# A change to a kernel

A Trainium2 kernel in Tile for eight cores. Each change is traced through the code before it is run; then its result is given, and at the end why.

## The reference

~~~python
import numpy as np
import jax
import jax.numpy as jnp
def _softmax(x, axis=-1):
    return jax.nn.softmax(x, axis=axis)
def _gelu(x):
    return jax.nn.gelu(x, approximate=True)
def _silu(x):
    return jax.nn.silu(x)
def _sigmoid(x):
    return jax.nn.sigmoid(x)
def _layernorm(x, axis=-1, eps=1e-05):
    m = jnp.mean(x, axis=axis, keepdims=True)
    v = jnp.var(x, axis=axis, keepdims=True)
    return (x - m) / jnp.sqrt(v + eps)
def _scatter_add(tgt, idx, src, axis=0):
    return tgt.at[idx].add(src)
def _segment_sum(src, seg, n):
    return jax.ops.segment_sum(src, seg, n)
kernel_name = 'mk_macaron_d1_jaxref_r8_df53ac'
def setup_float32(seed: int=0):
    np.random.seed(seed)
    _w = jnp.asarray
    def _L0_attn_setup():
        import jax, jax.numpy as jnp
        import numpy as np
        B, T, D, H = (64, 64, 128, 128)
        key = jax.random.key(0)
        k1, k2, k3 = jax.random.split(key, 3)
        scale = 0.02
        return {'x': jax.random.normal(k1, (B, T, D), dtype=jnp.float32), 'Wi': jax.random.normal(k2, (H, D), dtype=jnp.float32) * scale, 'bi': jnp.zeros((H,), dtype=jnp.float32), 'Wh': jax.random.normal(k3, (H, H), dtype=jnp.float32) * scale, 'bh': jnp.zeros((H,), dtype=jnp.float32)}
    _L0_attn_in = _L0_attn_setup()
    def _L0_ffn_setup():
        import jax, jax.numpy as jnp
        import numpy as np
        B, T, D, E = (4, 128, 128, 8)
        HD = 4 * D
        key = jax.random.key(0)
        k1, k2, k3, k4 = jax.random.split(key, 4)
        std = 0.5 * D ** (-0.5)
        bound = 3.0 ** 0.5 * std
        x = jax.random.normal(k1, (B, T, D), dtype=jnp.float32)
        router_w = jax.random.normal(k2, (E, D), dtype=jnp.float32) * 0.02
        expert_fc = jax.random.uniform(k3, (E, D, HD), dtype=jnp.float32, minval=-bound, maxval=bound)
        expert_proj = jax.random.normal(k4, (E, D, HD), dtype=jnp.float32) * 0.02
        return {'x': x, 'router_w': router_w, 'expert_fc': expert_fc, 'expert_proj': expert_proj}
    _L0_ffn_in = _L0_ffn_setup()
    _d = {'L0_attn_x': _L0_attn_in['x'], 'L0_attn_Wi': _L0_attn_in['Wi'], 'L0_attn_bi': _L0_attn_in['bi'], 'L0_attn_Wh': _L0_attn_in['Wh'], 'L0_attn_bh': _L0_attn_in['bh'], 'L0_ffn_router_w': _L0_ffn_in['router_w'], 'L0_ffn_expert_fc': _L0_ffn_in['expert_fc'], 'L0_ffn_expert_proj': _L0_ffn_in['expert_proj']}
    _x0 = _d['L0_attn_x']
    _d['L0_attn_x'] = jax.random.normal(jax.random.fold_in(jax.random.key(0), 1), (16, 512, 128), dtype=_x0.dtype)
    del _x0
    return _d
def reference_float32(L0_attn_x, L0_attn_Wi, L0_attn_bi, L0_attn_Wh, L0_attn_bh, L0_ffn_router_w, L0_ffn_expert_fc, L0_ffn_expert_proj):
    def _L0_attn_ref(x, Wi, bi, Wh, bh):
        import jax, jax.numpy as jnp
        import numpy as np
        B, T, D, H = (64, 64, 128, 128)
        xi = jnp.einsum('btd,hd->bth', x, Wi) + bi
        def step(h, xt):
            h_new = jnp.tanh(xt + h @ Wh.T + bh)
            return (h_new, h_new)
        h0 = jnp.zeros((x.shape[0], Wh.shape[0]), dtype=x.dtype)
        _, hs = jax.lax.scan(step, h0, jnp.swapaxes(xi, 0, 1))
        return jnp.swapaxes(hs, 0, 1)
    def _L0_ffn_ref(x, router_w, expert_fc, expert_proj):
        import jax, jax.numpy as jnp
        import numpy as np
        B, T, D, E = (4, 128, 128, 8)
        HD = 4 * D
        logits = jnp.einsum('btd,ed->bte', x, router_w)
        probs = jax.nn.softmax(logits, axis=-1)
        expert_ids = jnp.argmax(probs, axis=-1)
        mask = jax.nn.one_hot(expert_ids, E, dtype=x.dtype)
        h = jnp.einsum('btd,edh->ebth', x, expert_fc)
        h = jnp.square(jax.nn.relu(h))
        out_e = jnp.einsum('ebth,edh->ebtd', h, expert_proj)
        output = jnp.einsum('ebtd,bte->btd', out_e, mask)
        return output
    x = L0_attn_x
    x = x + 0.5 * _L0_ffn_ref(_layernorm(x, axis=-1), L0_ffn_router_w, L0_ffn_expert_fc, L0_ffn_expert_proj)
    x = x + _L0_attn_ref(_layernorm(x, axis=-1), L0_attn_Wi, L0_attn_bi, L0_attn_Wh, L0_attn_bh)
    x = x + 0.5 * _L0_ffn_ref(_layernorm(x, axis=-1), L0_ffn_router_w, L0_ffn_expert_fc, L0_ffn_expert_proj)
    return x
_drawn_inputs = setup_float32
def setup_float32(seed=0):
    import zlib
    import numpy as np
    out = dict(_drawn_inputs(seed))
    spreads = {'L0_attn_bi': (0.0, 0.1), 'L0_attn_bh': (0.0, 0.1)}
    factors = {}
    for name, (base, spread) in spreads.items():
        noise = np.random.default_rng([zlib.crc32(name.encode()), seed]).standard_normal(out[name].shape)
        drawn = base * np.exp(spread * noise) if base else spread * noise
        out[name] = jnp.asarray(drawn.astype(out[name].dtype))
    for name, factor in factors.items():
        out[name] = (out[name] * factor).astype(out[name].dtype)
    return out
def setup_inputs():
    return {k: jnp.asarray(v).astype(jnp.bfloat16) for k, v in setup_float32(0).items()}
def reference(**inputs):
    out = reference_float32(**{k: v.astype(jnp.float32) for k, v in inputs.items()})
    return jax.tree.map(lambda v: v.astype(jnp.bfloat16), out)
~~~

## The kernel

This version passes the check below.

~~~python
import numpy as np
import ml_dtypes
import concourse.bass as bass
import concourse.tile as tile
from concourse import mybir
from concourse.replica_groups import PhysicalAddress, get_dma_mask_from_physical, logical_to_physical_core_id
F32 = mybir.dt.float32
F16 = mybir.dt.float16
BF = mybir.dt.bfloat16
A = mybir.AluOpType
ACT = mybir.ActivationFunctionType
X = mybir.AxisListType.X
ENG = mybir.EngineType
E = 8
CAP = 64
SWEEPS = 4
LIMITS = (0.5, 0.5, 0.6 ** 8, CAP, 2048.5)
LEAD = 2.0
def input_shard_spec():
    return {"L0_attn_x": (("core_a", "core_b", "hbm"), None, None)}
def _consts():
    bf = ml_dtypes.bfloat16
    p = np.arange(128)
    u = []
    u.append(np.eye(128).astype(bf).view(np.uint16))
    u.append((p[:, None] < p[None, :]).astype(bf).view(np.uint16))
    u.append(np.eye(128).astype(np.float16).view(np.uint16))
    u.append(np.tile((np.arange(32) % 8 * 64)[None], (128, 1)).astype(bf).view(np.uint16))
    u.append((np.arange(8)[None] * 64 + p[:, None] % 64).astype(np.float16).view(np.uint16))
    return np.ascontiguousarray(np.concatenate(u, axis=1)).view(bf)
def pe(n, k=1):
    return k * (n * 0.000513 + 0.003)
def act(n, ap=0):
    return 0.05 + n * 0.000834 + 0.093 * ap
def dve(n, speed=1, ptr=0):
    return 0.066 + n / (960.0 * speed) + 0.06 * ptr
class Order:
    LAT = {"P": 0.2, "A": 0.14, "V": 0.15, "G": 0.15, "D": 0.0, "Q": 1.5, "X": 0.0}
    def __init__(self, banks):
        self.ops, self.last_w, self.last_r = [], {}, {}
        self.banks = banks
        self.users = {}
        self.bank = {}
    def op(self, eng, cost, fn, r=(), w=(), bonus=0.0):
        alts = eng if isinstance(eng, tuple) else ((eng, cost),)
        i = len(self.ops)
        deps = set()
        for k in r:
            deps.update(self.last_w.get(k, ()))
        for k in w:
            deps.update(self.last_w.get(k, ()))
            deps.update(self.last_r.get(k, ()))
        for k in r:
            self.last_r.setdefault(k, []).append(i)
        for k in w:
            self.last_w[k], self.last_r[k] = [i], []
        tiles = []
        for k in list(r) + list(w):
            if isinstance(k, tuple) and k[0] in self.banks:
                u = k[:2]
                if u not in tiles:
                    tiles.append(u)
                if i not in self.users.setdefault(u, []):
                    self.users[u].append(i)
        deps.discard(i)
        self.ops.append([alts, fn, deps, tiles, bonus])
        return i
    def run(self):
        n = len(self.ops)
        succ = [[] for _ in range(n)]
        for i, o in enumerate(self.ops):
            for d in o[2]:
                succ[d].append(i)
        cp = [0.0] * n
        for i in range(n - 1, -1, -1):
            alts = self.ops[i][0]
            c = min(a[1] for a in alts)
            lat = self.LAT[alts[0][0]]
            cp[i] = c + max([cp[s] + lat for s in succ[i]], default=0.0)
        prio = [cp[i] + self.ops[i][4] for i in range(n)]
        free = {e: 0.0 for e in "PAVGQ"}
        end, who = [None] * n, [None] * n
        slot_user = {c: [None] * k for c, k in self.banks.items()}
        todo = set(range(n))
        order = []
        def slot_for(u):
            if u in self.bank:
                return self.bank[u], 0.0
            best = None
            for s, v in enumerate(slot_user[u[0]]):
                if v is None:
                    t = 0.0
                elif any(end[i] is None for i in self.users[v]):
                    continue
                else:
                    t = max(end[i] for i in self.users[v]) + 0.15
                if best is None or t < best[1]:
                    best = (s, t)
            return best
        while todo:
            cand = []
            for i in todo:
                alts, fn, deps, tiles, _ = self.ops[i]
                if any(end[d] is None for d in deps):
                    continue
                t0, ok = 0.0, True
                for u in tiles:
                    b = slot_for(u)
                    if b is None:
                        ok = False
                        break
                    t0 = max(t0, b[1])
                if not ok:
                    continue
                for e, c in alts:
                    if e == "D":
                        cand.append((c, c, i, e, c))
                        continue
                    t = t0
                    for d in deps:
                        lat = 0.0 if (who[d] == e and e in "PA") else 2.0 if e == "Q" else self.LAT[who[d]]
                        t = max(t, end[d] + lat)
                    s = max(t, free.get(e, 0.0))
                    cand.append((s, s + c, i, e, c))
            assert cand, "no operation can be scheduled"
            best = {}
            for s, f, i, e, c in cand:
                if i not in best or f < best[i][1]:
                    best[i] = (s, f, i, e, c)
            cand = list(best.values())
            m = min(c[0] for c in cand)
            pick = max((c for c in cand if c[0] <= m + 0.05), key=lambda c: prio[c[2]])
            if pick[3] != "D":
                urgent = [c for c in cand if c[3] == pick[3] and c[0] < pick[0] + 0.25 and prio[c[2]] > prio[pick[2]] + 1.0]
                if urgent:
                    pick = max(urgent, key=lambda c: prio[c[2]])
            s, f, i, e, c = pick
            for u in self.ops[i][3]:
                if u not in self.bank:
                    self.bank[u] = slot_for(u)[0]
                    slot_user[u[0]][self.bank[u]] = u
            if e == "X":
                for k in "PAVG":
                    free[k] = max(free[k], s) + c
            elif e != "D":
                free[e] = f
            end[i], who[i] = f, e
            todo.remove(i)
            order.append((s, len(order), i, e))
            self.sched = order
            self.fin = end
        order.sort()
        return [(self.ops[i][1], e) for s, _, i, e in order], max(end)
def kernel(tc: tile.TileContext, ins: dict, outs: list) -> None:
    nc = tc.nc
    V, G, S, T = nc.vector, nc.gpsimd, nc.scalar, nc.tensor
    xin = ins["L0_attn_x"].rearrange("b (p j) d -> b p (j d)", j=4)
    Wi, Wh = ins["L0_attn_Wi"], ins["L0_attn_Wh"]
    bi, bh = ins["L0_attn_bi"], ins["L0_attn_bh"]
    rw, fc, pj = ins["L0_ffn_router_w"], ins["L0_ffn_expert_fc"], ins["L0_ffn_expert_proj"]
    out = outs[0]
    ctab = _consts()
    NC = ctab.shape[1]
    cdram = nc.inline_tensor(ctab, name="ctab")
    O = Order({"h": 2, "y": 2, "b": 2, "o": 1})
    slow = []
    bufs = {}
    def op(eng, cost, fn, r=(), w=(), bonus=0.0):
        if slow:
            fn(eng[0][0] if isinstance(eng, tuple) else eng)
        else:
            O.op(eng, cost, fn, r=r, w=w, bonus=bonus)
    with tc.sbuf_pool(name="sb", bufs=1) as sb, tc.psum_pool(name="ps", bufs=1) as ps:
        def buf(shape, dt, name):
            return sb.tile(shape, dt, name="s" + name if slow else name)
        phys = {c: [ps.tile([128, 512], F32, name=f"p{c}{k}") for k in range(2)] for c in "hyb"}
        os_ = ps.tile([128, 1024], F32, name="os")
        def P32(u):
            return phys[u[0]][O.bank.setdefault(u, len(O.bank) % 2)]
        def copy(e, out_, in_):
            if e == "A":
                S.copy(out=out_, in_=in_)
            else:
                V.tensor_copy(out=out_, in_=in_)
        def P16(u):
            return P32(u)[:, 0:256].bitcast(BF)
        def small(b, k):
            o_ = 256 + 512 * b + 32 * k
            return os_[:, o_:o_ + 32]
        chk = os_[:, 416:512]
        xs_ = [buf([128, 4, 128], BF, f"x{b}") for b in range(2)]
        xTs = [buf([128, 512], BF, f"xT{b}") for b in range(2)]
        xtr = ins["L0_attn_x"]
        rwn = buf([128, 8], BF, "rwn")
        cst = buf([128, NC], BF, "cst")
        fcn = [buf([128, 2, 512], BF, f"fcn{q}") for q in range(4)]
        pjT = [buf([128, 4, 4, 128], BF, f"pjT{q}") for q in range(2)]
        WiTn = buf([128, 128], BF, "WiTn")
        WhTn = buf([128, 128], BF, "WhTn")
        bias2 = buf([128, 2], BF, "bias2")
        nc.sync.dma_start_transpose(out=xTs[0][:].unsqueeze(1), in_=xtr[0])
        S.dma_start(out=rwn[:], in_=rw.rearrange("e d -> d e"))
        S.dma_start(out=cst[:], in_=cdram[:])
        S.dma_start(out=xs_[0][:].rearrange("p j d -> p (j d)"), in_=xin[0])
        for q in range(2):
            nc.sync.dma_start(out=fcn[q][:], in_=fc[2 * q:2 * q + 2].rearrange("e d h -> d e h"))
        nc.sync.dma_start_transpose(out=xTs[1][:].unsqueeze(1), in_=xtr[1])
        nc.sync.dma_start(out=xs_[1][:].rearrange("p j d -> p (j d)"), in_=xin[1])
        for q in range(2, 4):
            nc.sync.dma_start(out=fcn[q][:], in_=fc[2 * q:2 * q + 2].rearrange("e d h -> d e h"))
        for q in range(2):
            nc.sync.dma_start_transpose(out=pjT[q][:].rearrange("p c e d -> p c (e d)"),
                                        in_=pj[4 * q:4 * q + 4].rearrange("e d h -> (e d) h"))
        nc.sync.dma_start_transpose(out=WiTn[:].unsqueeze(1), in_=Wi[:, :])
        nc.sync.dma_start_transpose(out=WhTn[:].unsqueeze(1), in_=Wh[:, :])
        nc.sync.dma_start(out=bias2[:, 0:1], in_=bi[:].unsqueeze(1))
        nc.sync.dma_start(out=bias2[:, 1:2], in_=bh[:].unsqueeze(1))
        arrive = {"xT0": 2.7, "rwn": 2.9, "cst": 3.6, "fcn0": 4.3, "x0": 4.7, "fcn1": 5.4, "x1": 5.9, "xT1": 6.3,
                  "fcn2": 7.1, "fcn3": 8.0, "pjT0": 9.8, "pjT1": 11.9, "WiTn": 12.3, "WhTn": 13.4, "bias2": 7.2}
        for k, t in arrive.items():
            op("D", t, lambda e: None, w=[k])
        ident, upper = cst[:, 0:128], cst[:, 128:256]
        identh = cst[:, 256:384].bitcast(F16)
        base = cst[:, 384:416]
        pid8 = cst[:, 416:424].bitcast(F16)
        wz = buf([128, 512], BF, "wz")
        iot = buf([128, 512], F16, "iot")
        code = buf([128, E, 256], F16, "code")
        ones = buf([128, 128], BF, "ones")
        mhalf = buf([128, 4], F32, "mhalf")
        lim = buf([128, 5], F32, "lim")
        bad = buf([128, 3], BF, "bad")
        hit = buf([128, 5], F32, "hit")
        flag = buf([128, 1], mybir.dt.int32, "flag")
        s1 = buf([128, 128], BF, "s1")
        s2 = buf([128, 128], F32, "s2")
        sq8 = buf([128, 1], F32, "sq8")
        cen = buf([128, 128], BF, "cen")
        H = [[buf([128, 514], BF, f"H{b}{i}") for i in range(3)] for b in range(2)]
        rwc = buf([128, 8], F32, "rwc")
        mean = buf([128, 128], BF, "mean")
        rwT = buf([128, 16], BF, "rwT")
        fcs = buf([128, E, 512], BF, "fcs")
        bias = buf([128, 1], F32, "bias")
        wT = buf([128, 128], BF, "wT")
        WiT, WhT = wT[:], WhTn[:]
        op("V", 0.3, lambda e: V.memset(wz[:], 0.0), w=["wz"], bonus=99)
        op("A", 1.4, lambda e: S.activation(out=wz[:, 0:4], in_=wz[:, 4:8], func=ACT.Tanh), r=["wz"], w=["tables"], bonus=99)
        for k in range(18):
            op("P", 0.22, lambda e: T.matmul(os_[:, 0:256], lhsT=wz[:, 8:136], rhs=wz[:, 136:392], start=True, stop=True),
               r=["wz"], w=[("o", -1)], bonus=20)
        def pool_consts(e):
            G.iota(iot[:], pattern=[[1, 512]], base=0, channel_multiplier=0, allow_small_or_imprecise_dtypes=True)
            G.memset(ones[:], 1.0)
            G.memset(mean[:], 1.0 / 128)
            G.memset(mhalf[:], -0.5)
            for k, v in enumerate(LIMITS):
                G.memset(lim[:, k:k + 1], v)
            for hb in H[0] + H[1]:
                G.memset(hb[:, 0:2], 0.0)
        op("G", 0.9, pool_consts, w=["iot", "ones", "mean", "mhalf", "hz", "lim"], bonus=99)
        op("G", 1.9, lambda e: G.tensor_copy(out=code[:], in_=pid8.unsqueeze(2).to_broadcast([128, E, 256])),
           r=["cst"], w=["code"])
        op("P", 0.05, lambda e: T.matmul(small(0, 4)[:, 0:8], lhsT=mean[:], rhs=rwn[:], start=True, stop=True),
           r=["mean", "rwn"], w=["sm04"])
        op("V", 0.08, lambda e: V.tensor_tensor(out=rwc[:], in0=rwn[:], in1=small(0, 4)[:, 0:8], op=A.subtract),
           r=["sm04", "rwn"], w=["rwc"])
        op("V", 0.07, lambda e: V.tensor_copy(out=rwT[:, 0:8], in_=rwc[:]), r=["rwc"], w=["rwT"])
        op("V", 0.08, lambda e: V.tensor_tensor(out=rwT[:, 8:16], in0=rwc[:], in1=rwT[:, 0:8], op=A.subtract),
           r=["rwc", "rwT"], w=["rwT"])
        op("V", 0.1, lambda e: V.tensor_scalar(out=cen[:], in0=ident, scalar1=1.0 / 128, scalar2=None, op0=A.subtract),
           r=["cst"], w=["cen"])
        for e_ in range(E):
            u = ("h", f"fc{e_}")
            op("P", pe(512) * 1.5, lambda e, u=u, x=e_: T.matmul(P32(u)[:], lhsT=cen[:], rhs=fcn[x // 2][:, x % 2, :],
                                                                 start=True, stop=True),
               r=["cen", f"fcn{e_ // 2}"], w=[u])
            def ev(e, u=u, x=e_):
                if e == "A":
                    S.copy(out=fcs[:, x, :], in_=P32(u)[:])
                else:
                    V.tensor_copy(out=fcs[:, x, :], in_=P32(u)[:])
            op((("A", act(512)), ("V", dve(512))), 0, ev, r=[u], w=[("fcs", e_)])
        op("V", 0.07, lambda e: V.tensor_tensor(out=bias[:], in0=bias2[:, 0:1], in1=bias2[:, 1:2], op=A.add),
           r=["bias2"], w=["bias"])
        u = ("b", "wT")
        op("P", pe(128), lambda e, u=u: T.matmul(P32(u)[:, 0:128], lhsT=cen[:], rhs=WiTn[:], start=True, stop=True),
           r=["cen", "WiTn"], w=[u])
        op("A", act(128), lambda e, u=u: S.copy(out=wT[:], in_=P32(u)[:, 0:128]), r=[u], w=["wT"])
        u1, u2 = ("b", "n1"), ("b", "n2")
        op("P", pe(128), lambda e: T.matmul(P32(u1)[:, 0:128], lhsT=WhTn[:], rhs=WhTn[:], start=True, stop=True),
           r=["WhTn"], w=[u1], bonus=-30)
        op("A", act(128), lambda e: S.copy(out=s1[:], in_=P32(u1)[:, 0:128]), r=[u1], w=["s1"], bonus=-30)
        op("P", pe(128), lambda e: T.matmul(P32(u2)[:, 0:128], lhsT=s1[:], rhs=s1[:], start=True, stop=True),
           r=["s1"], w=[u2], bonus=-30)
        op("A", act(128) + 0.1, lambda e: S.activation(out=s2[:], in_=P32(u2)[:, 0:128], func=ACT.Square,
                                                       accum_out=sq8[:]), r=[u2], w=["sq8"], bonus=-30)
        op("G", 0.1, lambda e: G.tensor_copy(out=bad[:, 2:3], in_=sq8[:]), r=["sq8"], w=["bad2"], bonus=-30)
        def stats(src, kr, b, n, bon, times):
            st = buf([128, 4, 6], F32, f"st{n}{b}")
            mv = buf([128, 4, 2], F32, f"mv{n}{b}")
            ve = buf([128, 4], F32, f"ve{n}{b}")
            for j in range(4):
                op("V", 0.202, lambda e, j=j: V.bn_stats(out=st[:, j, :], in_=src[:, j, :]), r=[kr(j)], w=[("st", n, b, j)],
                   bonus=bon)
            def ag(e):
                for j in range(4):
                    V.bn_aggr(out=mv[:, j, :], in_=st[:, j, :])
            op("V", 0.35, ag, r=[("st", n, b, j) for j in range(4)], w=[("mv", n, b)], bonus=bon)
            op("V", 0.07, lambda e: V.tensor_scalar(out=ve[:], in0=mv[:, :, 1], scalar1=1e-5, scalar2=times, op0=A.add,
                                                     op1=A.mult),
               r=[("mv", n, b)], w=[("ve", n, b)], bonus=bon)
            return ve, ("ve", n, b)
        kept = {}
        def exact_ffn(src, lg, b, n, into=None):
            mx = buf([128, 4], F32, f"mx{n}{b}")
            c8 = buf([128, 8], F32, f"c8{n}{b}")
            oh = buf([128, 4, 8], F32, f"oh{n}{b}")
            r2 = buf([128, 4], F32, f"r2{n}{b}")
            sT = buf([128, 512], BF, f"sT{n}{b}")
            hT = buf([128, 4, 512], BF, f"hT{n}{b}")
            acc = buf([128, 4, 128], F32, f"acc{n}{b}")
            def wide(v):
                return v[:].unsqueeze(2).to_broadcast([128, 4, 8])
            G.iota(c8[:], pattern=[[-1, 8]], base=8, channel_multiplier=0, allow_small_or_imprecise_dtypes=True)
            V.tensor_reduce(out=mx[:], in_=lg, axis=X, op=A.max)
            V.tensor_tensor(out=oh[:], in0=lg, in1=wide(mx), op=A.is_ge)
            V.tensor_tensor(out=oh[:], in0=oh[:], in1=c8[:].unsqueeze(1).to_broadcast([128, 4, 8]), op=A.mult)
            V.tensor_reduce(out=mx[:], in_=oh[:], axis=X, op=A.max)
            V.tensor_tensor(out=oh[:], in0=oh[:], in1=wide(mx), op=A.is_equal)
            ve, _ = stats(src, lambda j: None, b, n, 0.0, 2.0)
            V.reciprocal(out=r2[:], in_=ve[:])
            V.tensor_tensor(out=oh[:], in0=oh[:], in1=wide(r2), op=A.mult)
            z = ("b", f"sT{n}{b}")
            for j in range(4):
                T.transpose(P16(z)[:, j * 128:(j + 1) * 128], src[:, j, :], ident)
            S.copy(out=sT[:], in_=P16(z))
            V.tensor_copy(out=acc[:], in_=src)
            for x in range(E):
                for c in range(4):
                    u = phys["h"][c % 2]
                    T.matmul(u[:], lhsT=fcs[:, x, c * 128:(c + 1) * 128], rhs=sT[:], start=True, stop=True)
                    S.activation(out=hT[:, c, :], in_=u[:], func=ACT.Relu)
                    V.tensor_tensor(out=hT[:, c, :], in0=hT[:, c, :], in1=hT[:, c, :], op=A.mult)
                u = phys["y"][x % 2]
                for j in range(4):
                    jj = slice(j * 128, (j + 1) * 128)
                    for c in range(4):
                        T.matmul(u[:, jj], lhsT=hT[:, c, jj], rhs=pjT[x // 4][:, c, x % 4, :], start=(c == 0), stop=(c == 3))
                    V.scalar_tensor_tensor(out=acc[:, j, :], in0=u[:, jj], scalar=oh[:, j, x:x + 1], in1=acc[:, j, :],
                                           op0=A.mult, op1=A.add)
            if into is None:
                into = buf([128, 4, 128], BF, f"res{n}{b}")[:]
            V.tensor_copy(out=into, in_=acc[:])
            return into
        def ffn(src, kr, lg, klg, b, n, bon):
            def K(*a):
                return a + (n, b)
            def o_(*a, **k):
                return op(*a, bonus=bon, **k)
            mx = buf([128, 4], F32, f"mx{n}{b}")
            oh = buf([128, 4, 8], BF, f"oh{n}{b}")
            sl = buf([128, 4, 8], F32, f"sl{n}{b}")
            slot = buf([128, 4], F32, f"slot{n}{b}")
            r2 = buf([128, 4], F32, f"r2{n}{b}")
            o_("V", 0.1, lambda e: V.tensor_reduce(out=mx[:], in_=lg, axis=X, op=A.max), r=[klg], w=[K("mx")])
            o_("V", 0.1, lambda e: V.tensor_tensor(out=oh[:], in0=lg, in1=mx[:].unsqueeze(2).to_broadcast([128, 4, 8]),
                                                   op=A.is_ge), r=[klg, K("mx")], w=[K("oh")])
            pos = small(b, 1)
            def rank(e):
                oh2 = oh[:].rearrange("p j e -> p (j e)")
                T.matmul(pos[:, 0:16], lhsT=ident, rhs=base[:, 0:16], start=True, stop=False)
                T.matmul(pos[:, 0:16], lhsT=upper, rhs=oh2[:, 0:16], start=False, stop=True)
                T.matmul(pos[:, 16:32], lhsT=ident, rhs=base[:, 16:32], start=True, stop=False)
                T.matmul(pos[:, 16:32], lhsT=upper, rhs=oh2[:, 16:32], start=False, stop=False)
                T.matmul(pos[:, 16:32], lhsT=ones[:], rhs=oh2[:, 0:16], start=False, stop=True)
            o_("P", 0.12, rank, r=["cst", "ones", K("oh")], w=[("pos", b)])
            kept[n, b] = r2
            cnt = chk[:, 32 * b + 16 * (n == "b"):][:, 0:16]
            def count(e):
                oh2 = oh[:].rearrange("p j e -> p (j e)")
                T.matmul(cnt, lhsT=ones[:], rhs=oh2[:, 0:16], start=True, stop=False)
                T.matmul(cnt, lhsT=ones[:], rhs=oh2[:, 16:32], start=False, stop=True)
            op("P", 0.05, count, r=["ones", K("oh")], w=[("cnt", n, b)], bonus=-30 if n == "a" else bon)
            o_("V", 0.1, lambda e: V.tensor_tensor(out=sl[:], in0=pos.rearrange("p (b e) -> p b e", e=8), in1=oh[:],
                                                   op=A.mult), r=[("pos", b), K("oh")], w=[K("sl")])
            o_("V", 0.1, lambda e: V.tensor_reduce(out=slot[:], in_=sl[:], axis=X, op=A.add), r=[K("sl")], w=[K("slot")])
            yield
            Pm = buf([128, 4, 512], BF, f"P{n}{b}")
            xsT = buf([128, E, 2, CAP], BF, f"xsT{n}{b}")
            for g in range(2):
                u = ("b", f"xs{n}{b}{g}")
                for t in range(2):
                    j = 2 * t + g
                    o_("V", dve(512, 4, 1), lambda e, j=j: V.tensor_scalar(
                        out=Pm[:, j, :], in0=iot[:], scalar1=slot[:, j:j + 1], scalar2=None, op0=A.is_equal),
                        r=["iot", K("slot")], w=[K("P", j)])
                    o_("P", pe(512), lambda e, u=u, j=j, t=t: T.matmul(
                        P32(u)[:], lhsT=src[:, j, :], rhs=Pm[:, j, :], start=(t == 0), stop=(t == 1)),
                        r=[K("P", j), kr(j)], w=[u])
                o_((("A", act(512)), ("V", dve(512))), 0, lambda e, u=u, g=g: copy(
                    e, xsT[:, :, g, :], P32(u)[:].rearrange("p (e s) -> p e s", e=E)), r=[u], w=[K("xsT", g)])
            s16 = buf([128, 4, 64], F16, f"s16{n}{b}")
            o_("G", 0.35, lambda e: G.tensor_copy(
                out=s16[:], in_=slot[:].unsqueeze(2).to_broadcast([128, 4, 64])),
                r=[K("slot")], w=[K("s16")])
            stT = buf([128, 256], F16, f"stT{n}{b}")
            u = ("b", f"sp{n}{b}")
            def spread(e, u=u):
                for t in range(2):
                    T.matmul(P32(u)[:, t * 128:(t + 1) * 128],
                             lhsT=s16[:, 2 * t:2 * t + 2, :].rearrange("p g c -> p (g c)"),
                             rhs=identh, start=True, stop=True)
            o_("P", pe(128, 2), spread, r=[K("s16"), "cst"], w=[u])
            o_("A", act(256), lambda e, u=u: S.copy(out=stT[:], in_=P32(u)[:, 0:256]), r=[u], w=[K("stT")])
            PT = buf([128, E, 256], BF, f"PT{n}{b}")
            for q in range(2):
                eh = slice(q * 4, q * 4 + 4)
                o_("V", dve(1024, 2), lambda e, eh=eh: V.tensor_tensor(
                    out=PT[:, eh, :], in0=stT[:].unsqueeze(1).to_broadcast([128, 4, 256]), in1=code[:, eh, :],
                    op=A.is_equal), r=[K("stT"), "code"], w=[K("PT", q)])
            ve, kve = stats(src, kr, b, n, bon, 2.0)
            o_("V", 0.09, lambda e: V.reciprocal(out=r2[:], in_=ve[:]), r=[kve], w=[K("r2")])
            hS = buf([128, E, 4, 128], BF, f"hS{n}{b}")
            yS = buf([128, E, 128], BF, f"yS{n}{b}")
            for x in range(E):
                u = ("h", f"h{n}{b}{x}")
                yu = ("y", f"y{n}{b}{x // 4}")
                hx = hS[:, x, :, :].rearrange("p c s -> p (c s)")
                def up(e, u=u, x=x):
                    for c in range(4):
                        T.matmul(P32(u)[:, c * 128:(c + 1) * 128], lhsT=fcs[:, x, c * 128:(c + 1) * 128],
                                 rhs=xsT[:, x, :, :].rearrange("p g s -> p (g s)"), start=True, stop=True)
                o_("P", pe(128, 4), up, r=[("fcs", x), K("xsT", 0), K("xsT", 1)], w=[u])
                o_("A", act(512), lambda e, u=u, hx=hx: S.activation(out=hx, in_=P32(u)[:], func=ACT.Relu),
                   r=[u], w=[K("hS", x)])
                def sq(e, hx=hx):
                    (V if e == "V" else G).tensor_tensor(out=hx, in0=hx, in1=hx, op=A.mult)
                o_((("V", dve(512, 2)), ("G", 1.11)), 0, sq, r=[K("hS", x)], w=[K("hS", x)])
                def down(e, yu=yu, x=x):
                    for c in range(4):
                        T.matmul(P32(yu)[:, (x % 4) * 128:(x % 4 + 1) * 128], lhsT=hS[:, x, c, :], rhs=pjT[x // 4][:, c, x % 4, :],
                                 start=(c == 0), stop=(c == 3))
                o_("P", pe(128, 4), down, r=[K("hS", x), f"pjT{x // 4}"], w=[yu + (x,)])
                if x % 4 == 3:
                    o_((("A", act(512)), ("V", dve(512))), 0, lambda e, yu=yu, x=x: copy(
                        e, yS[:, x - 3:x + 1, :], P32(yu)[:].rearrange("p (e d) -> p e d", d=128)),
                        r=[yu + (k,) for k in range(x - 3, x + 1)], w=[K("yS", x // 4)])
            res = buf([128, 4, 128], BF, f"res{n}{b}")
            u = ("o", f"o{n}{b}")
            for t in range(2):
                def comb(e, t=t):
                    for x in range(E):
                        for g in range(2):
                            gp = slice(g * 64, g * 64 + 64)
                            T.matmul(os_[:, g * 512 + t * 128:g * 512 + (t + 1) * 128],
                                     lhsT=PT[gp, x, t * 128:(t + 1) * 128],
                                     rhs=yS[gp, x, :], start=(x == 0), stop=(x == E - 1))
                o_("P", 0.62, comb, r=[K("yS", 0), K("yS", 1), K("PT", 0), K("PT", 1)], w=[u + (t,)])
                for g in range(2):
                    j = 2 * t + g
                    o_("V", 0.263, lambda e, j=j, g=g, t=t: V.scalar_tensor_tensor(
                        out=res[:, j, :], in0=os_[:, g * 512 + t * 128:g * 512 + (t + 1) * 128],
                        scalar=r2[:, j:j + 1], in1=src[:, j, :], op0=A.mult, op1=A.add),
                        r=[u + (t,), K("r2"), kr(j)] + (["if"] if n == "b" else []), w=[K("res", j)])
            yield res, lambda j: K("res", j)
        def logits_raw(b, bon):
            lg = small(b, 0)
            def mm(e):
                for j in range(4):
                    for k in range(2):
                        T.matmul(lg[:, j * 8:(j + 1) * 8], lhsT=xTs[b][:, j::4],
                                 rhs=rwT[:, k * 8:k * 8 + 8], start=(k == 0), stop=(k == 1))
            op("P", 0.25, mm, r=[f"xT{b}", "rwT"], w=[("lg", b)], bonus=bon)
            return lg.rearrange("p (j e) -> p j e", e=8), ("lg", b)
        def settled(b, bon, kh, new, old):
            d = buf([128, 512], BF, f"d{b}")
            m = buf([128, 2], F32, f"m{b}")
            op("G", 1.11, lambda e: G.tensor_tensor(out=d[:], in0=new[:, 2:514], in1=old[:, 2:514], op=A.subtract),
               r=kh, w=[("d", b)], bonus=bon)
            op("V", 0.62, lambda e: V.tensor_reduce(out=m[:, 0:1], in_=d[:], axis=X, op=A.max,
                                                   apply_absolute_value=True), r=[("d", b)], w=[("m", b, 0)], bonus=bon)
            op("V", 0.2, lambda e: V.tensor_reduce(out=m[:, 1:2], in_=new[:, 2:130], axis=X, op=A.max,
                                                   apply_absolute_value=True), r=kh, w=[("m", b, 1)], bonus=bon)
            op("V", 0.08, lambda e: V.scalar_tensor_tensor(out=bad[:, b:b + 1], in0=m[:, 1:2], scalar=1.0 / 64,
                                                           in1=m[:, 0:1], op0=A.mult, op1=A.is_lt),
               r=[("m", b, 0), ("m", b, 1)], w=[("bad", b)], bonus=bon)
        def rnn(x1, kr, b, bon):
            def K(*a):
                return a + ("r", b)
            def o_(*a, **k):
                return op(*a, bonus=bon, **k)
            ve, kve = stats(x1, kr, b, "r", bon, 1.0)
            rs = buf([128, 4], F32, f"rs{b}")
            o_("G", 0.85, lambda e: G.tensor_tensor(out=rs[:], in0=ve[:], in1=mhalf[:], op=A.pow), r=[kve, "mhalf"],
               w=[K("rs")])
            u = ("b", f"tp{b}")
            dr = buf([128, 4, 128], BF, f"dr{b}")
            for j in range(4):
                o_("V", 0.163, lambda e, j=j: V.tensor_scalar(out=dr[:, j, :], in0=ident, scalar1=rs[:, j:j + 1],
                                                              scalar2=None, op0=A.mult), r=["cst", K("rs")], w=[K("dr", j)])
                o_("P", pe(128), lambda e, j=j: T.matmul(P32(u)[:, j * 128:(j + 1) * 128], lhsT=x1[:, j, :],
                                                         rhs=dr[:, j, :], start=True, stop=True),
                   r=[K("dr", j), kr(j)], w=[u + (j,)])
            sd = buf([128, 4], F32, f"sd{b}")
            o_("V", 0.08, lambda e: V.tensor_tensor(out=sd[:], in0=ve[:], in1=rs[:], op=A.mult), r=[kve, K("rs")],
               w=[K("sd")])
            xT = buf([128, 512], BF, f"xnT{b}")
            o_("A", act(512), lambda e: S.copy(out=xT[:].rearrange("d (p j) -> d j p", j=4),
                                               in_=P32(u)[:].rearrange("d (j p) -> d j p", j=4)),
               r=[u + (j,) for j in range(4)], w=[K("xT")])
            X0 = H[b][2]
            v = ("b", f"xi{b}")
            o_("P", pe(512), lambda e: T.matmul(P32(v)[:], lhsT=WiT, rhs=xT[:], start=True, stop=True),
               r=["wT", K("xT")], w=[v])
            o_("V", dve(512, 1, 1), lambda e: V.tensor_scalar(out=X0[:, 2:514], in0=P32(v)[:], scalar1=bias[:], scalar2=None,
                                                              op0=A.add), r=[v, "bias", "hz"], w=[K("H", 2, 0), K("H", 2, 1)])
            l1 = small(b, 2)
            l2 = small(b, 3)
            def mm1(e):
                for j in range(4):
                    for k in range(2):
                        T.matmul(l1[:, j * 8:(j + 1) * 8], lhsT=xT[:, j::4],
                                 rhs=rwT[:, k * 8:k * 8 + 8], start=(k == 0), stop=(k == 1))
            o_("P", 0.25, mm1, r=[K("xT"), "rwT"], w=[K("l1")])
            l1s = buf([128, 4, 8], F32, f"l1s{b}")
            o_("V", 0.1, lambda e: V.tensor_tensor(out=l1s[:], in0=l1.rearrange("p (j e) -> p j e", e=8),
                                                   in1=sd[:].unsqueeze(2).to_broadcast([128, 4, 8]), op=A.mult),
               r=[K("l1"), K("sd")], w=[K("l1s")])
            if slow:
                cur = 1
                V.tensor_copy(out=H[b][1][:, 2:514], in_=X0[:, 2:514])
                with tc.For_i(0, 64):
                    for s in range(8):
                        w_ = phys["b"][s % 2]
                        T.matmul(w_[:], lhsT=ident, rhs=X0[:, 2:514], start=True, stop=False)
                        T.matmul(w_[:], lhsT=WhT, rhs=H[b][1][:, 1:513], start=False, stop=True)
                        S.activation(out=H[b][1][:, 2:514], in_=w_[:], func=ACT.Tanh)
            else:
                cur = 2
                for s in range(SWEEPS):
                    nx = s % 2
                    for q in range(2):
                        w_ = ("b", f"hp{b}{s}{q}")
                        def mm2(e, w_=w_, q=q, cur=cur):
                            c0 = q * 256
                            T.matmul(P32(w_)[:, 0:256], lhsT=ident, rhs=X0[:, c0 + 2:c0 + 258], start=True, stop=False)
                            T.matmul(P32(w_)[:, 0:256], lhsT=WhT, rhs=H[b][cur][:, c0 + 1:c0 + 257], start=False, stop=True)
                        o_("P", pe(256, 2), mm2, r=["WhTn", "cst", K("H", 2, q)] + [K("H", cur, k) for k in range(q + 1)], w=[w_])
                        o_("A", act(256), lambda e, w_=w_, q=q, nx=nx: S.activation(
                            out=H[b][nx][:, q * 256 + 2:q * 256 + 258], in_=P32(w_)[:, 0:256], func=ACT.Tanh),
                            r=[w_, "hz"], w=[K("H", nx, q)])
                    cur = nx
            hl = H[b][cur]
            kh = [K("H", cur, 0), K("H", cur, 1)]
            if not slow:
                settled(b, bon, kh + [K("H", 1 - cur, 0), K("H", 1 - cur, 1)], H[b][cur], H[b][1 - cur])
            def mm3(e):
                for j in range(4):
                    for k in range(2):
                        T.matmul(l2[:, j * 8:(j + 1) * 8], lhsT=hl[:, 2 + j:514:4],
                                 rhs=rwT[:, k * 8:k * 8 + 8], start=(k == 0), stop=(k == 1))
            o_("P", 0.25, mm3, r=kh + ["rwT"], w=[K("l2")])
            lg = buf([128, 4, 8], F32, f"lg2{b}")
            o_("V", 0.1, lambda e: V.tensor_tensor(out=lg[:], in0=l2.rearrange("p (j e) -> p j e", e=8), in1=l1s[:],
                                                   op=A.add), r=[K("l2"), K("l1s")], w=[K("lg")])
            z = ("b", f"ht{b}")
            def tr(e):
                for j in range(4):
                    T.transpose(P16(z)[:, j * 128:(j + 1) * 128], hl[:, 2 + j:514:4], ident)
            o_("P", pe(128, 4), tr, r=kh + ["cst"], w=[z])
            x2 = buf([128, 4, 128], BF, f"x2{b}")
            o_("V", dve(512, 2), lambda e: V.tensor_tensor(out=x2[:].rearrange("p j d -> p (j d)"), in0=P16(z),
                                                           in1=x1[:].rearrange("p j d -> p (j d)"), op=A.add),
               r=[z] + [kr(j) for j in range(4)], w=[K("x2")])
            return x2, (lambda j: K("x2")), lg[:], K("lg")
        every = [buf([128, 8, 2, 128], BF, f"every{k}") for k in range(4)]
        ov = out.rearrange("(r b) (p t j) d -> b t p r (j d)", r=8, t=2, j=2)
        col = []
        def path(phys, node):
            lg = [logical_to_physical_core_id(k, node) for k in range(128)]
            me = lg.index(phys)
            first = me - me % 8
            masks = [get_dma_mask_from_physical(lg[first + k], lg[first]) for k in range(8)]
            return lg[first], masks[me % 8], sum(bin(v).count("1") for v in masks)
        nodes = 128 if all(path(k, 0) == path(k, 1) for k in range(128)) else 512
        def send(k, src):
            def f(e):
                cc = col[0]
                for arm in tc.SwitchCoreId([ENG.Pool], n=nodes):
                    rank = arm.logical % 8
                    to, mask, total = path(arm.pa.phys, arm.node_id_4 % 2)
                    pa = PhysicalAddress.from_phys(to)
                    cc.remote_dma(every[k][:, rank, :, :], src, remote_sem=cc.sems[k], pid=pa.pnc, routing_id=pa.rid,
                                  dma_engine_mask=mask)
                    if rank == 0:
                        cc.wait_inc(cc.sems[k], total, acquire=[every[k][:]])
            return f
        def branch(e):
            rv = nc.values_load(flag[0:1, 0:1], engines=[ENG.PE, ENG.Activation, ENG.DVE, ENG.Pool, ENG.SP], min_val=0, max_val=1,
                                skip_runtime_bounds_check_because="the flag is a comparison's result, 0 or 1")
            slow.append(1)
            with tc.If(rv > 0, preferred_fallthrough_block=False):
                for b in range(2):
                    lg, _ = logits_raw(b, 0.0)
                    x1 = exact_ffn(xs_[b][:], lg, b, "a")
                    x2, _, lg, _ = rnn(x1, lambda j: None, b, 0.0)
                    exact_ffn(x2[:], lg, b, "b", into=fast[b][:])
                    V.memset(kept["b", b][:], 0.0)
            slow.pop()
        fast, mid = [], []
        for b in range(2):
            bon = LEAD if b == 0 else 0.0
            lg, klg = logits_raw(b, bon)
            x1, k1 = [*ffn(xs_[b], (lambda j, b=b: f"x{b}"), lg, klg, b, "a", bon)][1]
            mid.append(rnn(x1, k1, b, bon))
            fast.append(mid[b][0])
            if b == 0:
                op("D", 20.0, lambda e: None, w=["late"])
                def release(e):
                    for k in range(4):
                        G.memset(every[k][:], 0.0)
                op("G", 0.6, release, r=["late"], w=["every"])
        last = [ffn(*mid[b], b, "b", LEAD if b == 0 else 0.0) for b in range(2)]
        for g in last:
            next(g)
        op("P", 0.03, lambda e: T.matmul(chk[:, 64:67], lhsT=ones[:], rhs=bad[:], start=True, stop=True),
           r=["ones", "bad2", ("bad", 0), ("bad", 1)], w=["tot"])
        kc = [("cnt", n, b) for n in "ab" for b in range(2)]
        op("V", 0.12, lambda e: V.tensor_reduce(out=chk[:, 67:68], in_=chk[:, 0:64], axis=X, op=A.max), r=kc, w=["most"])
        op("V", 0.12, lambda e: V.tensor_reduce(out=chk[:, 68:69], in_=chk[:, 0:64], axis=X, op=A.add), r=kc, w=["sum"])
        op("V", 0.08, lambda e: V.tensor_tensor(out=hit[:], in0=chk[:, 64:69], in1=lim[:], op=A.is_gt),
           r=["tot", "most", "sum", "lim"], w=["hit"])
        op("V", 0.08, lambda e: V.tensor_reduce(out=flag[:], in_=hit[:], axis=X, op=A.max), r=["hit"], w=["flag"])
        op("X", 0.4, branch, r=["flag", ("r2", "b", 0), ("r2", "b", 1)], w=["if"])
        outs_ = [next(g) for g in last]
        for b in range(2):
            bon = LEAD if b == 0 else 0.0
            yo, ky = outs_[b]
            for t in range(2):
                op("G", 0.1, send(2 * b + t, yo[:, 2 * t:2 * t + 2, :]), r=[ky(2 * t), ky(2 * t + 1), "every"],
                   w=[("sent", b, t)], bonus=bon)
                op("Q", 1.6, lambda e: None, r=[("sent", b, t)], w=[("stored", b, t)], bonus=bon)
        order, span = O.run()
        print("MODEL", round(span, 2))
        engines = {ENG.PE, ENG.Activation, ENG.DVE, ENG.Pool}
        at = 1 + [fn for fn, e in order].index(release)
        with tc.manual_schedule(engines=engines):
            for fn, e in order[:at]:
                fn(e)
        with tc.collective(replica_groups=[list(range(8))], shared_outs=[v[:] for v in every], sems=4) as cc:
            col.append(cc)
            with tc.manual_schedule(engines=engines):
                for fn, e in order[at:]:
                    fn(e)
        for b in range(2):
            for t in range(2):
                nc.sync.dma_start(out=ov[b, t], in_=every[2 * b + t][:].rearrange("p r j d -> p r (j d)"))
~~~

## The check

Each version is built for the chip and then run in the instruction-level simulator with its race detector on. The run must end, and the outputs must be finite and agree with the reference within bounds. A version can fail by a data race, a semaphore race, a deadlock, NaN or inf, wrong values, a read of memory that it has not written, or a refusal by the build. The simulator fills memory that was never written with NaN and refuses most reads of bytes that still belong to an earlier tile. Tile gives a tile its slot at its first write; tiles of one tag take their slots in the order in which the code first writes them, while other ready work may be reordered; a deadlock over slots is found when the kernel is built.

## Change 1, to the kernel above

~~~diff
--- before.py
+++ after.py
@@ -14,7 +14,7 @@
 E = 8
 CAP = 64
 SWEEPS = 4
-LIMITS = (0.5, 0.5, 0.6 ** 8, CAP, 2048.5)
+LIMITS = (-0.5, 0.5, 0.6 ** 8, CAP, 2048.5)
 LEAD = 2.0
 def input_shard_spec():
     return {"L0_attn_x": (("core_a", "core_b", "hbm"), None, None)}
@@ -385,6 +385,8 @@
             o_("V", 0.1, lambda e: V.tensor_tensor(out=sl[:], in0=pos.rearrange("p (b e) -> p b e", e=8), in1=oh[:],
                                                    op=A.mult), r=[("pos", b), K("oh")], w=[K("sl")])
             o_("V", 0.1, lambda e: V.tensor_reduce(out=slot[:], in_=sl[:], axis=X, op=A.add), r=[K("sl")], w=[K("slot")])
+            ve, kve = stats(src, kr, b, n, bon, 2.0)
+            o_("V", 0.09, lambda e: V.reciprocal(out=r2[:], in_=ve[:]), r=[kve], w=[K("r2")])
             yield
             Pm = buf([128, 4, 512], BF, f"P{n}{b}")
             xsT = buf([128, E, 2, CAP], BF, f"xsT{n}{b}")
@@ -419,8 +421,6 @@
                 o_("V", dve(1024, 2), lambda e, eh=eh: V.tensor_tensor(
                     out=PT[:, eh, :], in0=stT[:].unsqueeze(1).to_broadcast([128, 4, 256]), in1=code[:, eh, :],
                     op=A.is_equal), r=[K("stT"), "code"], w=[K("PT", q)])
-            ve, kve = stats(src, kr, b, n, bon, 2.0)
-            o_("V", 0.09, lambda e: V.reciprocal(out=r2[:], in_=ve[:]), r=[kve], w=[K("r2")])
             hS = buf([128, E, 4, 128], BF, f"hS{n}{b}")
             yS = buf([128, E, 128], BF, f"yS{n}{b}")
             for x in range(E):
~~~

### Trace

1. The hunks in order.
 - `LIMITS[0]` goes from 0.5 to -0.5. It reaches `lim[:, 0:1]` by a Pool memset and is compared with `chk[:, 64]`.
 - In `ffn`, `stats(src, ..., 2.0)` and the reciprocal into `r2` are added before the first `yield`.
 - The same two statements are removed after the `PT` loop. Tiles `st`, `mv`, `ve` and `r2` keep their names and shapes.

2. Effect of -0.5. `chk[:, 64:67]` is `ones` times `bad`. `bad[:, 0]` holds the 0/1 result of `is_lt`, so the sum lies between 0 and 128. `0 > -0.5` holds, `hit[:, 0]` is 1 and `flag` is 1 on every core. The block `tc.If(rv > 0...)` now always runs, so its result has to be correct.

3. Is `r2` still zero when `res` is formed? The branch ends with `V.memset(kept["b", b][:], 0.0)`. Before the change, the `r2` write was recorded after the X operation that reads `("r2", "b", b)`, so `last_r` put the reciprocal behind the branch and the zero would have been lost. Now `next(g)` records the reciprocal first, and `r=["flag", ("r2", "b", 0), ("r2", "b", 1)]` puts the branch after it. `res` reads `K("r2")` and `"if"`, so it computes `os_ * 0 + src`. `src` is the fast `x2`, refilled by `into=fast[b][:]`. This closes correctly, provided `os_` is finite.

4. Can `os_` be non-finite? Second-half operations may straddle the branch, which reuses `phys["h"]`, `phys["y"]` and `phys["b"]`. An `xs` pair with `start=(t == 0)` may be split. On a chip, by the Trainium skill's PSUM page, the later matmul then adds or overwrites according to the bits; either yields finite numbers. The one bf16 reader of such a bank, the `x2` addition, precedes `stats` and hence `r2` and the branch. Zero times finite is zero.

5. `exact_ffn` arithmetic. `c8` is 8..1; the masked maximum selects the first winning expert, as argmax does. `ve` is 2(v+eps), so `oh * r2` carries 0.5·rs². `fcs` is centred by `cen`, making raw `x` sufficient. For x=0, c=0..3 fill `hT` through h banks 0,1,0,1; y bank 0 gets four column groups, each closed before the next start. x=3 uses y bank 1 and `pjT[0][:, c, 3, :]`; x=7 uses bank 1 and `pjT[1][:, c, 3, :]`. Token order (j,p) matches `oh[:, j, x:x+1]`. `acc` starts from `src`. Each Vector instruction has one PSUM tensor input at most.

6. Slow recurrence. `H[b][1][:, 2:514]` is seeded from `X0`, and column 1 is zero from `hb[:, 0:2]`. Trip 1 makes time 0 exact, since its previous state is column 1. Trip 256 makes the first 256 exact; 64·8 = 512 trips make all 512 exact. Banks alternate 0,1. Is the in-place tanh a race? The matmul reads `H[b][1][:, 1:513]` into PSUM and tanh reads that bank, so the write follows the reads by data dependency, tracked by Tile, which also places the loop's barriers.

7. Logits. Slow `l1s` is the normalised product times `ve*rs`, restoring the scale of `x1`; `l2` adds `hl` at stride 4. `cur = 1` selects `H[b][1]`. `small(b, 0)`, `small(b, 2)` and `small(b, 3)` do not overlap `pos` or `chk`, and fast `lg` values needed later are in SBUF.

8. Names and space. The slow tiles were already allocated while tracing the unchanged branch; the `s` prefix keeps them separate. No tile is added. In `ffn` "a", the moved statistics read `x0`/`x1` through `kr`, so DMA arrival is respected. Generator counts remain two yields, so `[...][1]` still gets `res`.

9. Could the host scheduler stall? The branch needs `flag` and both `r2`; those need both `x2`, none of which depends on `"if"`. An `o` slot held by a second-half comb waits on the branch; the branch itself needs no slot, but the first-half comb behind the `x2` of b=1 needs that `o` slot first, which the priorities likely give it. Every core takes the same arm, and sends come after `res`. No cycle shows. How the builder lowers a loop inside the `If` is not printed.

10. No fault remains. The riskiest access is the `r2` read in `res` after the zeroing memset, closed by the X operation's `("r2", "b", b)` reads now having an earlier writer. The remaining risk is the fallback's first real execution, with its loop under the conditional. The forecast is a pass through the exact path.

Verdict before the run: it passes the check (chance of passing: 82 in 100).

### Result

The version passed the check.

## Why change 1 passed

A near version gave wrong values:

~~~text
AssertionError: relative error 6.674232e-02 > 2e-2
assert 0.06674232400176715 < 0.02
~~~

From that version to this one:

~~~diff
--- before.py
+++ after.py
@@ -386,4 +386,6 @@
                                                    op=A.mult), r=[("pos", b), K("oh")], w=[K("sl")])
             o_("V", 0.1, lambda e: V.tensor_reduce(out=slot[:], in_=sl[:], axis=X, op=A.add), r=[K("sl")], w=[K("slot")])
+            ve, kve = stats(src, kr, b, n, bon, 2.0)
+            o_("V", 0.09, lambda e: V.reciprocal(out=r2[:], in_=ve[:]), r=[kve], w=[K("r2")])
             yield
             Pm = buf([128, 4, 512], BF, f"P{n}{b}")
@@ -420,6 +422,4 @@
                     out=PT[:, eh, :], in0=stT[:].unsqueeze(1).to_broadcast([128, 4, 256]), in1=code[:, eh, :],
                     op=A.is_equal), r=[K("stT"), "code"], w=[K("PT", q)])
-            ve, kve = stats(src, kr, b, n, bon, 2.0)
-            o_("V", 0.09, lambda e: V.reciprocal(out=r2[:], in_=ve[:]), r=[kve], w=[K("r2")])
             hS = buf([128, E, 4, 128], BF, f"hS{n}{b}")
             yS = buf([128, E, 128], BF, f"yS{n}{b}")
~~~

With `-0.5` as the first limit, `hit[:, 0]` compares a sum of 0/1 flags, at least 0, with -0.5. `flag` is therefore 1 and the exact path in `tc.If(rv > 0` always runs. It writes the finished result into `x2` through `into=fast[b][:]` and then zeroes the scale with `V.memset(kept["b", b][:], 0.0)`. The later `scalar=r2[:, j:j + 1], in1=src[:, j, :]` should then add `os_` times zero to that result.

The weak place is the order of the `r2` writes. `Order.op` takes dependencies from recording order. The branch is recorded between `next(g)` and the second `next(g)`, with `("r2", "b", 0)` and `("r2", "b", 1)` in its reads. Recorded before the `yield`, the reciprocal is the last writer the branch waits for, so the zero comes later and survives.

In the near version the reciprocal was recorded after the branch. The branch then had no `r2` writer to wait for, and the reciprocal, as a writer, waited for the branch as an earlier reader. It replaced the zero, so the fast FFN term was added on top of a finished result. That fits `relative error 6.674232e-02 > 2e-2`; the message names no tensor, but only these lines differ.

In the kernel before the change the late reciprocal did no harm as long as the branch was not taken. This rule comes from the code.

On a chip. No chip run of this version is shown, and a pass in the simulator leaves that open.

The trace in hindsight. Step 3 decided it: the branch's `r2` reads "now having an earlier writer", as step 10 puts it, and step 3 also named how the old placement lost the zero. The near run confirms that.

One false step, 4: "The one bf16 reader of such a bank". `exact_ffn` also reads `P16(z)`, in `S.copy(out=sT[:], in_=P16(z))`, in four calls inside the branch, and the branch's own `rnn` repeats the `x2` addition for each `b`. Each follows its own transposes, so the conclusion stands.

The pass settles, for the simulator, the doubt in step 9 about a loop inside the `If`, and step 4's worry that a half-finished fast operation might leave a non-finite `os_`. Step 9 said itself that the builder's lowering is not printed, so the code alone could not settle it.

To carry over. When a fallback branch neutralises a fast path by overwriting a scale, check that every ordinary write of that scale is recorded before the branch. A read key on the branch orders it only after writers already recorded; a writer recorded later is pushed behind it.
